# A change to a kernel

A Trainium2 kernel in Tile for eight cores. Each change is traced through the code before it is run; then its result is given, and at the end why.

## The inputs

From the reference program:

~~~python
kernel_name = 'mk_adj_ffn_d2_adj_r2_d70013'
~~~

The reference program's inputs, by name, type and shape, before any split over the cores:

~~~text
x: bfloat16 [128, 64, 128]
adj: bfloat16 [64, 64]
L0_gnn_W1: bfloat16 [128, 128]
L0_gnn_b1: bfloat16 [128]
L0_gnn_W2: bfloat16 [128, 128]
L0_gnn_b2: bfloat16 [128]
L0_ffn_Wg: bfloat16 [128, 8]
L0_ffn_bg: bfloat16 [8]
L0_ffn_W1: bfloat16 [8, 128, 512]
L0_ffn_b1: bfloat16 [8, 512]
L0_ffn_W2: bfloat16 [8, 512, 128]
L0_ffn_b2: bfloat16 [8, 128]
L1_gnn_Wg0: bfloat16 [128, 128]
L1_gnn_bg0: bfloat16 [128]
L1_gnn_Wg1: bfloat16 [128, 128]
L1_gnn_bg1: bfloat16 [128]
L1_gnn_Wih: bfloat16 [4, 512, 128]
L1_gnn_Whh: bfloat16 [4, 512, 128]
L1_gnn_bih: bfloat16 [4, 512]
L1_gnn_bhh: bfloat16 [4, 512]
L1_ffn_W1: bfloat16 [128, 512]
L1_ffn_b1: bfloat16 [512]
L1_ffn_Wg: bfloat16 [512, 8]
L1_ffn_bg: bfloat16 [8]
L1_ffn_Wd: bfloat16 [8, 512, 128]
L1_ffn_bd: bfloat16 [8, 128]
~~~

## The kernel

This version passes the check below. Parts that the changes do not touch are left out, as marked.

~~~python
import itertools
import concourse.bass as bass
from concourse import mybir
F32 = mybir.dt.float32
BF = mybir.dt.bfloat16
F16 = mybir.dt.float16
I32 = mybir.dt.int32
A = mybir.AluOpType
AF = mybir.ActivationFunctionType
X = mybir.AxisListType.X
SC = 15.0
KP = 0.4
N = 64
F1 = 64
F2 = 16
class Eig:
    def __init__(self, tc, adj, sb, ps, ps2, bg=None):
        self.tc, self.nc, self.adj, self.sb, self.ps, self.ps2 = tc, tc.nc, adj, sb, ps, ps2
        self.bg = []
        self.cs = ps2
    def work(self, n=1):
        for _ in range(n):
            for g in self.bg:
                next(g, None)
    def t(self, shape, dt=F32, name=None):
        pool = self.sb if name[:3] in ("st_", "ct_") or name == "e_TMP" else self.cs
        return pool.tile(shape, dt, name=name)
    def p(self, shape, tag, pool=None, dt=F32):
        tg, bufs = {"cps": ("A", 2), "ccp": ("B", 1), "sps": ("S", 2), "cnt1": ("N", 1), "cnt": ("C", 2), "tr": ("C", 2)}[tag]
        t = self.ps.tile([128, 512], F32, name=tag, tag=tg, bufs=bufs)
        return t[0 : shape[0], 0 : shape[1]]
    def consts(self):
        nc = self.nc
        self.zb = self.t([128, 320], BF, name="c_zb")
        nc.vector.memset(self.zb[:], 0.0)
        self.mh = self.t([128, 1], name="c_mh")
        nc.vector.memset(self.mh[:], -0.5)
        ones = self.t([128, 128], name="c_ones")
        nc.vector.memset(ones[:], 1.0)
        idf = self.t([128, 128], name="c_idf")
        nc.gpsimd.affine_select(out=idf[:], in_=ones[:], pattern=[[-1, 128]], compare_op=A.is_equal, fill=0.0, base=0, channel_multiplier=1)
        idb = self.t([128, 128], BF, name="c_idb")
        nc.vector.tensor_copy(idb[:], idf[:])
        self.ones, self.idf, self.idb = ones, idf, idb
        rowi = self.t([128, 64], name="c_rowi")
        nc.gpsimd.iota(rowi[:], pattern=[[1, 64]], base=0, channel_multiplier=0, allow_small_or_imprecise_dtypes=True)
        pid = self.t([128, 1], name="c_pid")
        nc.gpsimd.iota(pid[:], pattern=[[0, 1]], base=0, channel_multiplier=1, allow_small_or_imprecise_dtypes=True)
        self.rowi, self.pidx = rowi, pid
        half = self.t([128, 64], name="c_half")
        nc.gpsimd.memset(half[:], 0.5)
        self.half = half
        self.mh64 = self.t([128, 64], name="c_mh64")
        nc.gpsimd.memset(self.mh64[:], -0.5)
        kp = self.t([128, 64], name="c_kp")
        kpi = self.t([128, 64], name="c_kpi")
        nc.vector.memset(kp[:], -1.0 / KP)
        nc.vector.memset(kp[:, 0:1], 1.0)
        nc.vector.memset(kpi[:], -KP)
        nc.vector.memset(kpi[:, 0:1], 1.0)
        z = self.t([128, 64], name="c_z")
        nc.vector.memset(z[:], 0.0)
        self.zero = z
        kps = self.t([128, 64], name="c_kps")
        kpis = self.t([128, 64], name="c_kpis")
        nc.vector.tensor_tensor_scan(kps[:], kp[:], z[:], 1.0, A.mult, A.add)
        nc.vector.tensor_tensor_scan(kpis[:], kpi[:], z[:], 1.0, A.mult, A.add)
        self.kps, self.kpis = kps, kpis
        sh = self.t([128, 128], BF, name="c_sh")
        nc.gpsimd.memset(sh[:], 0.0)
        nc.gpsimd.affine_select(out=sh[:], in_=sh[:], pattern=[[-1, 128]], compare_op=A.not_equal, fill=1.0, base=0, channel_multiplier=1)
        nc.gpsimd.affine_select(out=sh[:], in_=sh[:], pattern=[[-1, 128]], compare_op=A.not_equal, fill=-1.0, base=1, channel_multiplier=1)
        self.sh = sh
        fold = self.t([128, 64], BF, name="c_fold")
        nc.vector.tensor_tensor(out=fold[:], in0=idf[:, 0:64], in1=idf[:, 64:128], op=A.add)
        self.fold = fold
        rep = self.t([128, 128], BF, name="c_rep")
        nc.vector.memset(rep[:], 0.0)
        nc.vector.tensor_copy(rep[0:64, 0:64], idf[0:64, 0:64])
        nc.vector.tensor_copy(rep[0:64, 64:128], idf[0:64, 0:64])
        self.rep = rep
        jc = self.t([128, 1], name="c_jc")
        nc.vector.tensor_copy(jc[:], pid[:])
        nc.vector.tensor_scalar(jc[64:128, :], pid[64:128, :], -64.0, None, A.add)
        self.jc = jc
    def setup(self):
        nc = self.nc
        ab = self.ab
        af = self.t([64, 64], name="s_af")
        nc.vector.tensor_copy(af[:], ab[:])
        sps = self.p([128, 64], "cps")
        nc.tensor.matmul(sps[0:64, :], lhsT=ab[:], rhs=self.idb[0:64, 0:64], start=True, stop=False)
        nc.tensor.matmul(sps[0:64, :], lhsT=self.idb[0:64, 0:64], rhs=ab[:], start=False, stop=True)
        S = self.t([64, 64], name="s_S")
        rs = self.t([64, 1], name="s_rs")
        nc.vector.tensor_copy(S[:], sps[0:64, :])
        nc.vector.tensor_reduce(out=rs[:], in_=S[:], axis=X, op=A.add)
        dg = self.t([64, 1], name="s_dg")
        junk = self.t([64, 64], name="s_junk")
        nc.vector.tensor_tensor_reduce(out=junk[:], in0=af[:], in1=self.idf[0:64, 0:64], scale=1.0, scalar=0.0, op0=A.mult, op1=A.add, accum_out=dg[:])
        deg = self.t([64, 1], name="s_deg")
        nc.vector.tensor_tensor(out=deg[:], in0=rs[:], in1=dg[:], op=A.subtract)
        mask = self.t([64, 1], name="s_mask")
        nc.vector.tensor_scalar(mask[:], deg[:], 0.0, None, A.is_gt)
        degc = self.t([64, 1], name="s_degc")
        nc.vector.tensor_scalar(degc[:], deg[:], 1e-30, None, A.max)
        d = self.t([64, 1], name="s_d")
        nc.gpsimd.tensor_tensor(out=d[:], in0=degc[:], in1=self.mh[0:64, :], op=A.pow)
        nc.vector.tensor_tensor(out=d[:], in0=d[:], in1=mask[:], op=A.mult)
        M1 = self.t([64, 64], name="s_M1")
        nc.vector.tensor_scalar(M1[:], S[:], d[:], SC / 2, A.mult, A.mult)
        mps = self.p([128, 64], "cps")
        nc.tensor.matmul(mps[0:64, :], lhsT=M1[:], rhs=self.idf[0:64, 0:64], start=True, stop=True)
        im = self.t([64, 1], name="s_im")
        nc.vector.tensor_scalar(im[:], mask[:], -SC, SC, A.mult, A.add)
        M = self.t([64, 64], name="s_M")
        nc.vector.tensor_scalar(M[:], mps[0:64, :], d[:], None, A.mult)
        nc.vector.scalar_tensor_tensor(out=M[:], in0=self.idf[0:64, 0:64], scalar=im[:], in1=M[:], op0=A.mult, op1=A.add)
        self.M = M
        self.bound = (S, d, im)
    def grid(self):
        nc = self.nc
        S, d, im = self.bound
        G = 64 * F1
        ra = self.t([64, 1], name="s_ra")
        bn = self.t([64, 1], name="s_bn")
        bnd = self.t([128, 1], name="s_bnd")
        lam0 = self.t([64, F1], name="s_lam0")
        lam = self.t([64, F1], name="s_lam")
        pb = self.t([128, F2], name="s_pb")
        nc.gpsimd.iota(lam0[:], pattern=[[1, F1]], base=0, channel_multiplier=F1, allow_small_or_imprecise_dtypes=True)
        nc.gpsimd.iota(pb[:], pattern=[[1, F2]], base=0, channel_multiplier=0, allow_small_or_imprecise_dtypes=True)
        nc.gpsimd.tensor_scalar(lam0[:], lam0[:], 2.0 / G, 1.0 / G - 1.0, A.mult, A.add)
        nc.gpsimd.tensor_scalar(pb[:], pb[:], 2.0 / (G * F2), 1.0 / (G * F2), A.mult, A.add)
        self.probe = pb
        nc.vector.tensor_reduce(out=ra[:], in_=S[:], axis=X, op=A.add, apply_absolute_value=True)
        yield 1
        nc.gpsimd.tensor_tensor(out=bn[:], in0=ra[:], in1=d[:], op=A.mult)
# ... lines 139 to 153 left out
    def lanczos(self):
        nc = self.nc
        w = F1
        RC = self.t([64, 64], name="l_RC")
        AL = self.t([64, 64], name="l_AL")
        S = self.t([64, 64], name="l_S")
        IS = self.t([64, 64], name="l_IS")
        nal = self.t([64, 64], name="t_nal")
        b = self.t([64, 64], name="t_b")
        B = self.t([64, 64], name="l_B")
        nc.vector.tensor_copy(B[:], self.M[:])
        nc.vector.tensor_copy(RC[:, 0:1], self.idf[0:64, 0:1])
        R = [self.t([64, 64], name="l_R%d" % i) for i in range(2)]
# ... lines 167 to 174 left out
        P = self.t([64, (N + 1) * w], name="st_Pa")
        Sg = self.t([64, (N + 1) * w], BF, name="ct_sa")
        Sp = self.t([64, N * w], BF, name="ct_pa")
        LA = [self.t([64, w], name="l_LA%d" % i) for i in range(2)]
        UU = [self.t([64, w], name="l_UU%d" % i) for i in range(2)]
# ... lines 180 to 202 left out
        def grid_count(c):
            for i in range(ends[c - 1] if c else 0, ends[c]):
                nc.tensor.matmul(cnt[:], lhsT=self.idb[0:64, 0:64], rhs=Sp[:, i * w : (i + 1) * w], start=(i == 0), stop=(i == N - 1))
        def tables(k):
            nc.vector.tensor_scalar(nal[:, k : k + 1], AL[:, k : k + 1], -KP, None, A.mult)
            if k > 0:
                nc.vector.tensor_tensor(out=b[:, k - 1 : k], in0=S[:, k : k + 1], in1=IS[:, k - 1 : k], op=A.mult)
        def lu_op():
            if lu is not None:
                next(lu, None)
# ... lines 213 to 257 left out
    def tables(self):
        nc = self.nc
        sqS = self.t([64, 64], name="t_sqS")
        nc.gpsimd.tensor_tensor(out=sqS[:], in0=self.IS[:], in1=self.mh64[0:64, :], op=A.pow)
        self.sqS = sqS
        tp = self.t([64, 64], name="t_tp")
        nc.gpsimd.tensor_tensor(out=tp[:], in0=self.kps[0:64, :], in1=self.IS[:], op=A.mult)
        self.tp = tp
    def sturm(self, lam, nal, b, w, lhsT):
        nc = self.nc
        P = self.t([128, (N + 1) * w], name="st_Pb")
# ... lines 269 to 272 left out
        LA = [self.t([128, w], name="st_la%d" % i) for i in range(4)]
        UU = [self.t([128, w], name="st_uu%d" % i) for i in range(2)]
# ... lines 275 to 300 left out
    def eigenvalues(self):
        nc = self.nc
        w = F1
        G = 64.0 * w
# ... lines 305 to 311 left out
        E = self.t([64, 128], BF, name="e_E")
# ... lines 313 to 318 left out
        D = self.t([64, w + 1], BF, name="e_D")
# ... lines 320 to 330 left out
        F = F2
# ... lines 332 to 353 left out
        W = self.t([128, F], name="e_W")
# ... lines 355 to 361 left out
        PS = self.t([128, 64], name="e_PS")
        TMP = self.t([128, 64 * F], name="e_TMP")
# ... lines 364 to 366 left out
    def vectors(self):
        nc = self.nc
        PS = self.PS
# ... lines 370 to 381 left out
        nc.vector.tensor_tensor_scan(cs[:, 1:65], oh[:], oh[:], 0.0, A.add, A.max)
        le = self.t([64, 64], mybir.dt.uint8, name="v_le")
        nc.vector.tensor_scalar(le[:], cs[:, 0:64], 0.5, None, A.is_lt)
        P1 = self.t([64, 64], name="v_P1")
# ... lines 386 to 393 left out
        C = self.t([64, 64], name="v_C")
# ... lines 395 to 397 left out
        V = self.t([64, 64], name="v_V")
# ... lines 399 to 406 left out
    def ludet(self):
# ... lines 408 to 413 left out
        Z = self.t([32, 32], name="u_Z")
# ... lines 415 to 420 left out
        DD = self.t([32, 2], name="u_DD")
# ... lines 422 to 441 left out
    def signs(self):
        nc = self.nc
        V = self.V
# ... lines 445 to 449 left out
        nc.vector.tensor_tensor(out=u[:, 0:2], in0=u[:, 0:2], in1=dps[:], op=A.mult)
        mk = self.t([64, 2], mybir.dt.uint8, name="g_mk")
        ua = self.t([64, 2], name="g_ua")
        nc.scalar.activation(out=ua[:], in_=u[:, 0:2], func=AF.Abs)
# ... lines 454 to 461 left out
    def transpose(self, src, name):
        nc = self.nc
        ps = self.p([64, 64], "tr")
        nc.tensor.matmul(ps[:], lhsT=src, rhs=self.idf[0:64, 0:64], start=True, stop=True)
        o = self.t([64, 64], name=name)
        nc.vector.tensor_copy(o[:], ps[:])
        return o
    def refine(self):
        nc = self.nc
        RT = self.transpose(self.RC[:], "r_RT")
        CT = self.transpose(self.C[:], "r_CT")
        ups = self.p([64, 64], "tr")
        nc.tensor.matmul(ups[:], lhsT=RT[:], rhs=CT[:], start=True, stop=True)
        U = self.t([64, 64], name="r_U")
        nc.vector.tensor_copy(U[:], ups[:])
        ups2 = self.p([64, 64], "tr")
        nc.tensor.matmul(ups2[:], lhsT=CT[:], rhs=RT[:], start=True, stop=True)
        UT = self.t([64, 64], name="r_UT")
        nc.vector.tensor_copy(UT[:], ups2[:])
        mps = self.p([64, 64], "tr")
        nc.tensor.matmul(mps[:], lhsT=self.M[:], rhs=U[:], start=True, stop=True)
        MU = self.t([64, 64], name="r_MU")
        nc.vector.tensor_scalar(MU[:], mps[:], KP, None, A.mult)
        lps = self.p([64, 64], "tr")
        nc.tensor.matmul(lps[:], lhsT=self.lj[0:64, :].to_broadcast([64, 64]), rhs=self.idf[0:64, 0:64], start=True, stop=True)
        lr = self.t([64, 64], name="r_lr")
        nc.vector.tensor_copy(lr[:], lps[:])
        Di = self.t([64, 64], name="r_Di")
        idn = self.idf[0:64, 0:64]
        nc.vector.scalar_tensor_tensor(out=Di[:], in0=lr[:], scalar=self.lj[0:64, :], in1=idn, op0=A.subtract, op1=A.add)
        nc.vector.reciprocal(Di[:], Di[:])
        nc.vector.tensor_tensor(out=Di[:], in0=Di[:], in1=idn, op=A.subtract)
        gps = self.p([64, 64], "tr")
        nc.tensor.matmul(gps[:], lhsT=U[:], rhs=U[:], start=True, stop=True)
        Gn = self.t([64, 64], name="r_G")
        nc.vector.tensor_tensor(out=Gn[:], in0=idn, in1=gps[:], op=A.subtract)
        sps = self.p([64, 64], "tr")
        nc.tensor.matmul(sps[:], lhsT=U[:], rhs=MU[:], start=True, stop=True)
        lg = self.t([64, 64], name="r_lg")
        nc.vector.tensor_tensor(out=lg[:], in0=lr[:], in1=Gn[:], op=A.mult)
        E = self.t([64, 64], name="r_E")
        nc.vector.tensor_tensor(out=E[:], in0=sps[:], in1=lg[:], op=A.add)
        nc.vector.tensor_tensor(out=E[:], in0=E[:], in1=Di[:], op=A.mult)
        nc.vector.tensor_scalar(Gn[:], Gn[:], 0.5, 1.0, A.mult, A.add)
        nc.vector.tensor_tensor(out=Gn[:], in0=Gn[:], in1=idn, op=A.mult)
        nc.vector.tensor_tensor(out=E[:], in0=E[:], in1=Gn[:], op=A.add)
        up = self.p([64, 64], "tr")
        nc.tensor.matmul(up[:], lhsT=UT[:], rhs=E[:], start=True, stop=True)
        upT = self.p([64, 64], "tr")
        nc.tensor.matmul(upT[:], lhsT=E[:], rhs=UT[:], start=True, stop=True)
        return up, upT
    def solve1(self):
        self.setup()
        self.lanczos()
        self.work(1000)
    def solve2(self):
        self.eigenvalues()
        for _ in self.lu:
            pass
        self.vectors()
        self.signs()
        return self.refine()
T = 8
def input_shard_spec():
    return {"x": (("core_a", "core_b", "hbm"), None, None)}
GO = (1, 0, 2, 3)
class Net:
    def __init__(self, tc, ins, out, sb, ps):
        self.tc, self.nc, self.ins, self.out, self.sb, self.ps = tc, tc.nc, ins, out, sb, ps
        self.sb2 = None
        self.nb = {}
    def t(self, shape, dt=F32, name=None, bufs=None):
        pool = self.sb2 or self.sb
        return pool.tile(shape, dt, name=name, tag=name, bufs=bufs or 1)
    def pt(self, tag):
        return self.ps.tile([128, 512], F32, name="ps" + tag, tag=tag, bufs=self.nb.get(tag, 2))
    def load(self):
        nc, ins = self.nc, self.ins
        self.eig = Eig(self.tc, ins["adj"], self.ep, self.ps, self.sb, None)
        self.eig.ab = self.t([64, 64], BF, name="s_ab")
        nc.sync.dma_start(out=self.eig.ab[:], in_=ins["adj"])
        xb = self.t([128, T, 128], BF, name="xb")
        q = [nc.sync, nc.sync, nc.sync]
        xr = ins["x"].rearrange("(t b) n f -> t (b n) f", b=2)
        for t in range(T):
            q[1].dma_start(out=xb[:, t, :], in_=xr[t])
        self.xb = xb
        ww = self.t([128, 2, 128], BF, name="ww")
        q[1].dma_start(out=ww[:, 0, :], in_=ins["L0_gnn_W1"])
        q[1].dma_start(out=ww[:, 1, :], in_=ins["L0_gnn_W2"][:, :])
        cols = self.t([37, 128], BF, name="cols")
        q[1].dma_start(out=cols[0:1, :], in_=ins["L0_gnn_b1"].unsqueeze(0))
        q[1].dma_start(out=cols[1:33, :], in_=ins["L0_ffn_b1"].rearrange("e (c p) -> (e c) p", p=128))
        self.lbT = self.t([128, 4, 128], BF, name="lbT")
        nc.gpsimd.memset(self.lbT[:], 0.0)
        q[1].dma_start(out=self.lbT[0:4, :, :], in_=ins["L1_gnn_bih"].rearrange("e (g q) -> g e q", q=128))
        q[1].dma_start(out=self.lbT[4:8, :, :], in_=ins["L1_gnn_bhh"].rearrange("e (g q) -> g e q", q=128))
        q[1].dma_start(out=cols[33:37, :], in_=ins["L1_ffn_b1"].rearrange("(c p) -> c p", p=128))
        rows = self.t([1, 400], BF, name="rows")
        o = 0
        for n, m in (("L0_gnn_b2", 128), ("L1_gnn_bg0", 128), ("L1_gnn_bg1", 128), ("L0_ffn_bg", 8), ("L1_ffn_bg", 8)):
            q[1].dma_start(out=rows[:, o : o + m], in_=ins[n].unsqueeze(0))
            o += m
        b2 = self.t([8, 2, 128], BF, name="b2")
        q[1].dma_start(out=b2[:, 0, :], in_=ins["L0_ffn_b2"][:, :])
        q[1].dma_start(out=b2[:, 1, :], in_=ins["L1_ffn_bd"][:, :])
        gw = self.t([128, 8], BF, name="gw")
        q[1].dma_start(out=gw[:], in_=ins["L0_ffn_Wg"][:, :])
        wg = self.t([128, 2, 128], BF, name="wg")
        q[1].dma_start(out=wg[:, 0, :], in_=ins["L1_gnn_Wg0"][:, :])
        q[1].dma_start(out=wg[:, 1, :], in_=ins["L1_gnn_Wg1"][:, :])
        self.wih = self.t([128, 16, 128], BF, name="wih")
        q[2].dma_start(out=self.wih[:], in_=ins["L1_gnn_Wih"].rearrange("e (c p) f -> p (e c) f", p=128))
        self.whh = self.t([128, 16, 128], BF, name="whh")
        q[2].dma_start(out=self.whh[:], in_=ins["L1_gnn_Whh"].rearrange("e (c p) f -> p (e c) f", p=128))
        self.w1 = self.t([128, 8, 512], BF, name="w1")
        q[2].dma_start(out=self.w1[:], in_=ins["L0_ffn_W1"].rearrange("e d h -> d e h"))
        self.w2 = self.t([128, 8, 4, 128], BF, name="w2")
        q[2].dma_start(out=self.w2[:], in_=ins["L0_ffn_W2"].rearrange("e (c p) d -> p e c d", p=128))
        self.fw1 = self.t([128, 512], BF, name="fw1")
        q[2].dma_start(out=self.fw1[:], in_=ins["L1_ffn_W1"][:, :])
        self.fwg = self.t([128, 4, 8], BF, name="fwg")
        q[2].dma_start(out=self.fwg[:], in_=ins["L1_ffn_Wg"].rearrange("(c p) e -> p c e", p=128))
        self.wd = self.t([128, 8, 4, 128], BF, name="wd")
        q[2].dma_start(out=self.wd[:], in_=ins["L1_ffn_Wd"].rearrange("e (c p) d -> p e c d", p=128))
        self.ww, self.cols, self.rows, self.b2, self.gw, self.wg = ww, cols, rows, b2, gw, wg
    def pre(self):
        nc = self.nc
        xh = self.t([128, T, 128], name="xh")
        for h in range(2):
            yield from self.ln(self.xb, xh, h, nc.gpsimd)
        self.xh = xh
        wwf = self.t([128, 2, 128], name="wwf")
        nc.gpsimd.tensor_copy(wwf[:], self.ww[:])
        self.wwf = wwf
        yield 1
        self.gwf = self.t([128, 8], name="gwf")
        nc.gpsimd.tensor_copy(self.gwf[:], self.gw[:])
        yield 1
        self.wgf = self.t([128, 2, 128], name="wgf")
        nc.gpsimd.tensor_copy(self.wgf[:], self.wg[:])
        yield 1
        self.b2f = self.t([8, 2, 128], name="b2f")
        nc.gpsimd.tensor_copy(self.b2f[:], self.b2[:])
        yield 1
    def pre2(self):
        nc = self.nc
        idb = self.eig.idb
        for _ in range(14):
            yield 1
        c = self.pt("D")
        nc.tensor.matmul(c[:, 0:37], lhsT=self.cols[0:37, :], rhs=idb[0:37, 0:37], start=True, stop=True)
        yield 1
        col = self.t([128, 37], name="col")
        nc.scalar.copy(out=col[:], in_=c[:, 0:37])
        self.col = col
        tmp = self.t([128, 4], name="indt")
        nc.gpsimd.tensor_tensor(out=tmp[:], in0=idb[:, 0:4], in1=idb[:, 4:8], op=A.add)
        nc.gpsimd.tensor_scalar(tmp[:, 2:3], tmp[:, 2:3], 2.0, None, A.mult)
        self.ind = self.t([128, 4, 128], BF, name="ind")
        for k, g in enumerate(GO):
            nc.gpsimd.tensor_copy(self.ind[:, k, :], tmp[:, g : g + 1].to_broadcast([128, 128]))
        p = self.pt("D")
        nc.tensor.matmul(p[:, 0:400], lhsT=self.ob[:], rhs=self.rows[:], start=True, stop=True)
        yield 1
        self.bro = self.t([128, 400], name="bro")
        nc.scalar.copy(out=self.bro[:], in_=p[:, 0:400])
        yield 1
        ab = self.eig.ab
        bd = self.t([128, 128], name="bda")
        nc.gpsimd.memset(bd[:], 0.0)
        p = self.pt("D")
        nc.tensor.matmul(p[0:64, 0:64], lhsT=ab[:], rhs=idb[0:64, 0:64], start=True, stop=True)
        yield 1
        nc.scalar.copy(out=bd[0:64, 0:64], in_=p[0:64, 0:64])
        nc.scalar.copy(out=bd[64:128, 64:128], in_=p[0:64, 0:64])
        self.bda = bd
        yield 1
        self.wT = []
        for nm, src in (("wihT", self.wih), ("whhT", self.whh)):
            o = self.t([128, 16, 128], BF, name=nm)
            for g in range(4):
                p = self.pt("D")
                for k in range(4):
                    nc.tensor.matmul(p[:, k * 128 : k * 128 + 128], lhsT=src[:, g * 4 + k, :], rhs=idb[:], start=True, stop=True)
                    if k % 2:
                        yield 1
                pv = p[:].rearrange("p (t f) -> p t f", f=128)
                sc = 1.0 if nm == "wihT" else 0.5
                nc.scalar.activation(out=o[:, g * 4 : g * 4 + 4, :], in_=pv, func=AF.Copy, scale=sc)
                nc.scalar.activation(out=o[:, g * 4 + 2, :], in_=p[:, 256:384], func=AF.Copy, scale=2 * sc)
                yield 1
            self.wT.append(o)
        xh, wwf = self.xh, self.wwf
        xT = self.t([128, T * 128], name="xT")
        y = self.t([128, T, 128], name="y")
        for h in range(2):
            yield from self.tr32(xh, h, [(nc.scalar, xT)])
        for h in range(2):
            p = self.pt("D")
            for t in range(4):
                tt = h * 4 + t
                nc.tensor.matmul(p[:, t * 128 : t * 128 + 128], lhsT=xT[:, tt * 128 : tt * 128 + 128], rhs=wwf[:, 0, :], start=True, stop=True)
                yield 2
            nc.scalar.copy(out=y[:, h * 4 : h * 4 + 4, :], in_=p[:].rearrange("p (t f) -> p t f", f=128))
            yield 1
        self.y, self.xT = y, xT
    def ln(self, x, xh, h, eng=None):
        nc = self.nc
        st = self.t([128, 4, 6], name="ln_st", bufs=2)
        mv = self.t([128, 4, 2], name="ln_mv", bufs=2)
        for t in range(4):
            nc.vector.bn_stats(out=st[:, t, :], in_=x[:, h * 4 + t, :])
            yield 1
        for t in range(4):
            nc.vector.bn_aggr(out=mv[:, t, :], in_=st[:, t, :])
            yield 1
        rs = self.t([128, 4], name="ln_rs", bufs=2)
        nc.gpsimd.tensor_scalar(rs[:], mv[:, :, 1], 1e-5, None, A.add)
        nc.gpsimd.tensor_tensor(out=rs[:], in0=rs[:], in1=self.mhalf[:], op=A.pow)
        for t in range(4):
            (eng or nc.vector).tensor_scalar(xh[:, h * 4 + t, :], x[:, h * 4 + t, :], mv[:, t, 0:1], rs[:, t : t + 1], A.subtract, A.mult)
            yield 1
    def tr32(self, xh, h, outs):
        nc = self.nc
        p = self.pt("D")
        for t in range(4):
            nc.tensor.matmul(p[:, t * 128 : t * 128 + 128], lhsT=xh[:, h * 4 + t, :], rhs=self.eig.idf[:], start=True, stop=True)
            yield 2
        for eng, o in outs:
            if eng is nc.scalar:
                eng.copy(out=o[:, h * 512 : h * 512 + 512], in_=p[:])
            else:
                eng.tensor_copy(o[:, h * 512 : h * 512 + 512], p[:])
        yield 1
    def run(self, g):
        for _ in g:
            pass
    def lnh(self, x, h, tag):
        nc = self.nc
        st = self.t([128, 4, 6], name="ln_st%d" % h)
        mv = self.t([128, 4, 2], name="ln_mv%d" % h)
        xh = self.t([128, 4, 128], name="xh_%d" % h)
        for t in range(4):
            nc.vector.bn_stats(out=st[:, t, :], in_=x[:, t, :])
        for t in range(4):
            nc.vector.bn_aggr(out=mv[:, t, :], in_=st[:, t, :])
        rs = self.t([128, 4], name="ln_rs%d" % h)
        nc.gpsimd.tensor_scalar(rs[:], mv[:, :, 1], 1e-5, None, A.add)
        nc.gpsimd.tensor_tensor(out=rs[:], in0=rs[:], in1=self.mhalf[:], op=A.pow)
        yield
        for t in range(4):
            nc.vector.tensor_scalar(xh[:, t, :], x[:, t, :], mv[:, t, 0:1], rs[:, t : t + 1], A.subtract, A.mult)
        yield
        p = self.pt(tag)
        for t in range(4):
            nc.tensor.transpose(p[:, t * 128 : t * 128 + 128], xh[:, t, :], self.eig.idf[:])
        yield
        return p
    def gnn0pre(self, up, upT):
        nc = self.nc
        bu = self.t([128, 128], name="bu")
        but = self.t([128, 128], name="but")
        nc.gpsimd.memset(bu[:], 0.0)
        nc.gpsimd.memset(but[:], 0.0)
        nc.vector.tensor_copy(bu[0:64, 0:64], up)
        nc.scalar.copy(out=bu[64:128, 64:128], in_=up)
        nc.vector.tensor_copy(but[0:64, 0:64], upT)
        nc.scalar.copy(out=but[64:128, 64:128], in_=upT)
        self.bu, self.but = bu, but
    def rowb(self, i):
        return self.bro[:, i * 128 : i * 128 + 128].unsqueeze(1).to_broadcast([128, 4, 128])
    def row8(self, i):
        return self.bro[:, 384 + i * 8 : 392 + i * 8].unsqueeze(1).to_broadcast([128, 4, 8])
    def gnn0(self, h):
        nc = self.nc
        hT = self.t([128, 512], name="g_h%d" % h)
        o = self.t([128, 4, 128], name="g_o%d" % h)
        p = self.pt("A")
        for t in range(4):
            nc.tensor.matmul(p[:, t * 128 : t * 128 + 128], lhsT=self.y[:, h * 4 + t, :], rhs=self.bu[:], start=True, stop=True)
        nc.scalar.activation(out=hT[:], in_=p[:], func=AF.Relu, bias=self.col[:, 0:1])
        yield
        p = self.pt("B")
        for t in range(4):
            nc.tensor.matmul(p[:, t * 128 : t * 128 + 128], lhsT=hT[:, t * 128 : t * 128 + 128], rhs=self.wwf[:, 1, :], start=True, stop=True)
        nc.vector.tensor_tensor(out=o[:], in0=p[:].rearrange("p (t f) -> p t f", f=128), in1=self.rowb(0), op=A.add)
        yield
        p = self.pt("A")
        for t in range(4):
            nc.tensor.matmul(p[:, t * 128 : t * 128 + 128], lhsT=self.but[:], rhs=o[:, t, :], start=True, stop=True)
        nc.vector.tensor_tensor(out=self.X[h][:], in0=self.xb[:, h * 4 : h * 4 + 4, :], in1=p[:].rearrange("p (t f) -> p t f", f=128), op=A.add)
    def bias_acc(self, w, i, h):
        nc = self.nc
        wT = self.t([8, 512], name="wTt%d" % h, bufs=1)
        p = self.pt("E")
        for t in range(4):
            nc.tensor.transpose(p[0:8, t * 128 : t * 128 + 128], w[:, t, :], self.eig.idf[:])
        nc.scalar.copy(out=wT[:], in_=p[0:8, :])
        p = self.pt("E")
        for t in range(4):
            nc.tensor.matmul(p[:, t * 128 : t * 128 + 128], lhsT=wT[:, t * 128 : t * 128 + 128], rhs=self.b2f[:, i, :], start=True, stop=True)
        xs = self.X[h][:]
        nc.vector.tensor_tensor(out=xs, in0=xs, in1=p[:].rearrange("p (t f) -> p t f", f=128), op=A.add)
    def bc(self, ap):
        return ap.unsqueeze(2).to_broadcast([128, 4, 8])
    def gate0(self, h):
        nc = self.nc
        yield
        p = yield from self.lnh(self.X[h], h, "E")
        zT = self.t([128, 512], name="zT_%d" % h)
        z16 = self.t([128, 512], F16, name="z16_%d" % h)
        nc.scalar.copy(out=zT[:], in_=p[:])
        nc.vector.tensor_copy(z16[:], p[:])
        yield
        lp = self.pt("E")
        for t in range(4):
            nc.tensor.matmul(lp[:, t * 8 : t * 8 + 8], lhsT=zT[:, t * 128 : t * 128 + 128], rhs=self.gwf[:], start=True, stop=True)
        lg = self.t([128, 4, 8], name="lg%d" % h)
        nc.vector.tensor_tensor(out=lg[:], in0=lp[:, 0:32].rearrange("p (t e) -> p t e", e=8), in1=self.row8(0), op=A.add)
        yield
        m8 = self.t([128, 4, 8], name="m8%d" % h)
        for t in range(4):
            nc.vector.max(out=m8[:, t, :], in_=lg[:, t, :])
        df = self.t([128, 4], name="df%d" % h)
        nc.vector.tensor_tensor(out=df[:], in0=m8[:, :, 0], in1=m8[:, :, 1], op=A.subtract)
        ww = self.t([128, 2, 4], name="w12%d" % h)
        nc.scalar.activation(out=df[:], in_=df[:], func=AF.Tanh, scale=0.5)
        w = self.t([128, 4, 8], name="w_e%d" % h)
        wb = self.t([128, 4, 8], name="w_b%d" % h)
        nc.vector.tensor_tensor(out=w[:], in0=lg[:], in1=self.bc(m8[:, :, 0]), op=A.is_equal)
        nc.vector.tensor_tensor(out=wb[:], in0=lg[:], in1=self.bc(m8[:, :, 1]), op=A.is_equal)
        nc.vector.tensor_scalar(ww[:, 0, :], df[:], 0.5, 0.5, A.mult, A.add)
        nc.vector.tensor_scalar(ww[:, 1, :], df[:], -0.5, 0.5, A.mult, A.add)
        nc.vector.tensor_tensor(out=w[:], in0=w[:], in1=self.bc(ww[:, 0, :]), op=A.mult)
        nc.vector.tensor_tensor(out=wb[:], in0=wb[:], in1=self.bc(ww[:, 1, :]), op=A.mult)
        nc.vector.tensor_tensor(out=w[:], in0=w[:], in1=wb[:], op=A.add)
        return z16, w
    def ffn0(self, h, z16, w):
        nc = self.nc
        Xh = self.X[h]
        Hs = {}
        def first(e, c):
            if c == 0:
                Hs[e] = self.t([128, 4, 512], F16, name="H", bufs=4)
            p = self.pt("A")
            nc.tensor.matmul(p[:], lhsT=self.w1[:, e, c * 128 : c * 128 + 128], rhs=z16[:], start=True, stop=True)
            nc.scalar.activation(out=Hs[e][:, c, :], in_=p[:], func=AF.Gelu, bias=self.col[:, 1 + e * 4 + c : 2 + e * 4 + c])
        for c in range(4):
            first(0, c)
            yield
        for e in range(8):
            H = Hs[e]
            p = self.pt("B")
            for t in range(4):
                if e < 7:
                    first(e + 1, t)
                for c in range(4):
                    nc.tensor.matmul(p[:, t * 128 : t * 128 + 128], lhsT=H[:, c, t * 128 : t * 128 + 128], rhs=self.w2[:, e, c, :], start=(c == 0), stop=(c == 3))
                yield
            for t in range(4):
                nc.vector.scalar_tensor_tensor(out=Xh[:, t, :], in0=p[:, t * 128 : t * 128 + 128], scalar=w[:, t, e : e + 1], in1=Xh[:, t, :], op0=A.mult, op1=A.add)
            if e == 1:
                self.bias_acc(w, 0, h)
    def gnn1(self, h):
        nc = self.nc
        p = yield from self.lnh(self.X[h], h, "D")
        zT = self.t([128, 512], name="zT_%d" % h)
        nc.scalar.copy(out=zT[:], in_=p[:])
        y = self.t([128, 4, 128], name="s_y%d" % h)
        h1 = self.t([128, 512], name="s_h%d" % h)
        hv = self.t([128, 512], F16, name="s_hv%d" % h)
        src = zT
        for l in range(2):
            p = self.pt("D")
            for t in range(4):
                nc.tensor.matmul(p[:, t * 128 : t * 128 + 128], lhsT=src[:, t * 128 : t * 128 + 128], rhs=self.wgf[:, l, :], start=True, stop=True)
            nc.vector.tensor_tensor(out=y[:], in0=p[:].rearrange("p (t f) -> p t f", f=128), in1=self.rowb(1 + l), op=A.add)
            yield
            p = self.pt("D")
            for t in range(4):
                nc.tensor.matmul(p[:, t * 128 : t * 128 + 128], lhsT=y[:, t, :], rhs=self.bda[:], start=True, stop=True)
            nc.scalar.activation(out=(hv if l else h1)[:], in_=p[:], func=AF.Relu)
            src = h1
            yield
        return hv
    def lstm(self, h, hvt):
        nc = self.nc
        hv = hvt[:].rearrange("p (b t) -> p b t", t=64)
        wih, whh = self.wT
        M = 128
        st = lambda out, in0, k, in1, o0, o1: nc.vector.scalar_tensor_tensor(out=out, in0=in0, scalar=k, in1=in1, op0=o0, op1=o1)
        def cell(p, nw, b0, nb):
            n = nb * nw
            C = hh = None
            for t in range(p):
                ps = self.ps.tile([128, 4, M], F32, name="psL", tag="L", bufs=2)
                g = self.t([128, 4, M], name="lg_%d" % h, bufs=4)
                x = hv[:, b0 : b0 + nb, t : (nw - 1) * p + t + 1 : p]
                k0 = 0 if t else 1
                nc.tensor.matmul(ps[:, k0:4, 0:n], lhsT=self.lbT[:, p - 1, :], rhs=self.ind[:, k0:4, 0:n], start=True, stop=False)
                for k in range(k0, 4):
                    nc.tensor.matmul(ps[:, k, 0:n].rearrange("q (b w) -> q b w", w=nw), lhsT=wih[:, (p - 1) * 4 + GO[k], :], rhs=x, start=False, stop=(t == 0 and k == 3))
                if t:
                    for k in range(4):
                        nc.tensor.matmul(ps[:, k, 0:n], lhsT=whh[:, (p - 1) * 4 + GO[k], :], rhs=hh[:, 0:n], start=False, stop=(k == 3))
                nc.scalar.activation(out=g[:, k0:4, 0:n], in_=ps[:, k0:4, 0:n], func=AF.Tanh, scale=0.5)
                yield
                a = self.t([128, M], name="la_%d" % h, bufs=4)
                st(a[:, 0:n], g[:, 1, 0:n], 1.0, g[:, 2, 0:n], A.add, A.mult)
                if t > 0:
                    b = self.t([128, M], name="lb_%d" % h, bufs=4)
                    st(b[:, 0:n], g[:, 0, 0:n], 1.0, C[:, 0:n], A.add, A.mult)
                    st(a[:, 0:n], b[:, 0:n], 0.5, a[:, 0:n], A.mult, A.add)
                C = a
                th = self.t([128, M], name="lth_%d" % h, bufs=4)
                nc.scalar.activation(out=th[:, 0:n], in_=C[:, 0:n], func=AF.Tanh, scale=0.5)
                if t < p - 1:
                    hh = self.t([128, M], F16, name="lhh_%d" % h, bufs=4)
                    st(hh[:, 0:n], g[:, 3, 0:n], 1.0, th[:, 0:n], A.add, A.mult)
                else:
                    so = self.t([128, M], name="lso_%d" % h, bufs=4)
                    nc.gpsimd.tensor_scalar(so[:, 0:n], g[:, 3, 0:n], 0.5, 0.5, A.mult, A.add)
                    o = hv[:, b0 : b0 + nb, p - 1 : (nw - 1) * p + p : p]
                    r = lambda v: v[:, 0:n].rearrange("q (b w) -> q b w", w=nw)
                    nc.vector.tensor_tensor(out=o, in0=r(so), in1=r(th), op=A.mult)
                yield
        def chain(b0, nb):
            for p in range(1, 5):
                nw = 64 // p
                m = max(1, -(-nb * nw // M))
                for i in range(m):
                    yield from cell(p, nw, b0 + i * nb // m, nb // m)
        run = [chain(0, 4), chain(4, 4)]
        while run:
            for c in list(run):
                if next(c, 0) == 0:
                    run.remove(c)
                yield
        p = self.pt("D")
        for t in range(4):
            nc.tensor.matmul(p[:, t * 128 : t * 128 + 128], lhsT=hvt[:, t * 128 : t * 128 + 128], rhs=self.eig.idb[:], start=True, stop=True)
        xs = self.X[h][:]
        nc.vector.tensor_tensor(out=xs, in0=xs, in1=p[:].rearrange("p (t f) -> p t f", f=128), op=A.add)
    def ffn1(self, h):
        nc = self.nc
        p = yield from self.lnh(self.X[h], h, "E")
        z16 = self.t([128, 512], F16, name="z16_%d" % h)
        nc.vector.tensor_copy(z16[:], p[:])
        H = self.t([128, 4, 512], F16, name="H", bufs=4)
        for c in range(4):
            p = self.pt("A")
            nc.tensor.matmul(p[:], lhsT=self.fw1[:, c * 128 : c * 128 + 128], rhs=z16[:], start=True, stop=True)
            nc.scalar.activation(out=H[:, c, :], in_=p[:], func=AF.Gelu, bias=self.col[:, 33 + c : 34 + c])
            yield
        lp = self.pt("E")
        for t in range(4):
            for c in range(4):
                nc.tensor.matmul(lp[:, t * 8 : t * 8 + 8], lhsT=H[:, c, t * 128 : t * 128 + 128], rhs=self.fwg[:, c, :], start=(c == 0), stop=(c == 3))
        lg = self.t([128, 4, 8], name="lgb%d" % h)
        yield
        mx = self.t([128, 4], name="mxb%d" % h)
        lv = lp[:, 0:32].rearrange("p (t e) -> p t e", e=8)
        nc.vector.tensor_tensor(out=lg[:], in0=lv, in1=self.row8(1), op=A.add)
        nc.vector.tensor_reduce(out=mx[:], in_=lg[:], axis=X, op=A.max)
        nc.vector.tensor_tensor(out=lg[:], in0=lg[:], in1=self.bc(mx[:]), op=A.subtract)
        th = self.t([128, 4, 8], name="thb%d" % h)
        nc.scalar.activation(out=th[:], in_=lg[:], func=AF.Tanh, scale=0.5)
        dn = self.t([128, 4, 8], name="dnb%d" % h)
        nc.vector.tensor_scalar(dn[:], th[:], -1.0, 1.0, A.mult, A.add)
        nc.vector.reciprocal(dn[:], dn[:])
        nc.vector.scalar_tensor_tensor(out=dn[:], in0=th[:], scalar=1.0, in1=dn[:], op0=A.add, op1=A.mult)
        sm = self.t([128, 4], name="smb%d" % h)
        nc.vector.tensor_reduce(out=sm[:], in_=dn[:], axis=X, op=A.add)
        nc.vector.reciprocal(sm[:], sm[:])
        w = self.t([128, 4, 8], name="w_f%d" % h)
        nc.vector.tensor_scalar(w[:], lg[:], 0.0, None, A.is_ge)
        nc.vector.tensor_tensor(out=w[:], in0=w[:], in1=self.bc(sm[:]), op=A.mult)
        yield
        self.bias_acc(w, 1, h)
        yield
        Xh = self.X[h]
        for pr in range(2):
            xo = self.t([128, 2, 128], BF, name="xo%d%d" % (h, pr))
            for t in (2 * pr, 2 * pr + 1):
                for eb in range(2):
                    p = self.pt("B")
                    for c in range(4):
                        nc.tensor.matmul(p[:].rearrange("p (e f) -> p e f", f=128), lhsT=H[:, c, t * 128 : t * 128 + 128], rhs=self.wd[:, eb * 4 : eb * 4 + 4, c, :], start=(c == 0), stop=(c == 3))
                    for k in range(4):
                        e = eb * 4 + k
                        nc.vector.scalar_tensor_tensor(out=Xh[:, t, :] if e < 7 else xo[:, t - 2 * pr, :], in0=p[:, k * 128 : k * 128 + 128], scalar=w[:, t, e : e + 1], in1=Xh[:, t, :], op0=A.mult, op1=A.add)
                    yield
            self.send(h * 2 + pr, xo)
    def send(self, i, xo):
        nc = self.nc
        ev = self.t([128, 8, 256], BF, name="ev%d" % i)
        mine = xo[:].rearrange("p t f -> p (t f)")
        with self.tc.collective(replica_groups=[list(range(8))], shared_outs=[ev[:]], sems=1) as cc:
            (recv,) = cc.sems
            cc.remote_dma_broadcast_einops(ev[:], mine, remote_sem=recv, repeat="R p f -> S p R f")
            cc.wait_inc(recv, 16, acquire=[ev[:]])
        ov = self.out.rearrange("(r q t b) n f -> q r (b n) t f", r=8, q=4, b=2)
        for r in range(8):
            (nc.sync, nc.sync)[r % 2].dma_start(out=ov[i, r], in_=ev[:, r, :].rearrange("p (t f) -> p t f", f=128))
    def go(self):
        nc = self.nc
        self.ep = self.tc.tile_pool(name="ep", bufs=1)
# ... lines 970 to 976 left out
        PS = lambda n: self.tc.tile_pool(name=n, bufs=2, space=bass.MemoryType.PSUM)
# ... lines 978 to 984 left out
        with self.tc.tile_pool(name="sb2", bufs=1) as self.sb2:
# ... lines 986 to 990 left out
    def mix(self, a, b, na, nb):
        live, res, ca, cb = [True, True], [None, None], 0, 0
        while live[0] or live[1]:
            i = 0 if live[0] and (not live[1] or ca * nb <= cb * na) else 1
            try:
                next((a, b)[i])
            except StopIteration as r:
                live[i], res[i] = False, r.value
            ca, cb = ca + (i == 0), cb + (i == 1)
        return res
    def all(self, g):
        return self.mix(g, iter(()), 1, 1)[0]
    def head(self, h):
        yield from self.gnn0(h)
        return (yield from self.gate0(h))
    def rec(self, h):
        hv = yield from self.gnn1(h)
        yield from self.lstm(h, hv)
    def rest(self):
        self.X = [self.t([128, 4, 128], name="X%d" % h) for h in range(2)]
        g0 = self.all(self.head(0))
        g1 = self.mix(self.head(1), self.ffn0(0, *g0), 1, 3)[0]
        self.all(self.rec(0))
        self.all(self.ffn0(1, *g1))
        self.all(self.rec(1))
        self.all(self.ffn1(0))
        self.all(self.ffn1(1))
        self.dbg()
    def man1(self, *e):
        return self.tc.manual_schedule(engines={getattr(mybir.EngineType, k) for k in e})
    def man(self):
        E = mybir.EngineType
        return self.tc.manual_schedule(engines={E.PE, E.DVE, E.Activation, E.Pool})
    def dbg(self):
        pass
def kernel(tc, ins, outs):
    nc = tc.nc
    with tc.tile_pool(name="sb", bufs=1) as sb:
        full = lambda v: v[tuple(slice(None) for _ in v.shape)]
        Net(tc, {k: full(v) for k, v in ins.items()}, full(outs[0]), sb, None).go()
~~~

## The check

Each version is built for the chip and then run in the instruction-level simulator with its race detector on. The run must end, and the outputs must be finite and agree with the reference within bounds. A version can fail by a data race, a semaphore race, a deadlock, NaN or inf, wrong values, a read of memory that it has not written, or a refusal by the build. The simulator fills memory that was never written with NaN and refuses most reads of bytes that still belong to an earlier tile. Tile gives a tile its slot at its first write; tiles of one tag take their slots in the order in which the code first writes them, while other ready work may be reordered; a deadlock over slots is found when the kernel is built. The race detector takes semaphore waits and drains, with what follows from them, as order. Queue order serves between TensorE's matmuls and transposes, except in the row-tile case below; on another engine it does not order a compute instruction's write after an earlier compute instruction's read, whatever the distance. It also counts as data races, when nothing orders them, two engines on one PSUM bank and 32-partition quadrant, reads included; two matmuls from different row tiles of one tiling mode into one bank and quadrant; and two Pool instructions in which different Q7 cores both read or both write the same 16 partitions, the cores being counted from each operand's start partition. A wait on an engine's compute instruction covers its earlier compute instructions. Most reads of SBUF or PSUM bytes last written under another tensor's name are refused, padding included.

## Change 1, to the kernel above

~~~diff
--- before.py
+++ after.py
@@ -4,6 +4,7 @@
 F32 = mybir.dt.float32
 BF = mybir.dt.bfloat16
 F16 = mybir.dt.float16
+FR = mybir.dt.float32r
 I32 = mybir.dt.int32
 A = mybir.AluOpType
 AF = mybir.ActivationFunctionType
@@ -594,11 +595,13 @@
         wwf = self.t([128, 2, 128], name="wwf")
         nc.gpsimd.tensor_copy(wwf[:], self.ww[:])
         self.wwf = wwf
+        self.wwr = self.t([128, 128], FR, name="wwr")
+        nc.gpsimd.tensor_copy(self.wwr[:], self.ww[:, 1, :])
         yield 1
         self.gwf = self.t([128, 8], name="gwf")
         nc.gpsimd.tensor_copy(self.gwf[:], self.gw[:])
         yield 1
-        self.wgf = self.t([128, 2, 128], name="wgf")
+        self.wgf = self.t([128, 2, 128], FR, name="wgf")
         nc.gpsimd.tensor_copy(self.wgf[:], self.wg[:])
         yield 1
         self.b2f = self.t([8, 2, 128], name="b2f")
@@ -628,8 +631,8 @@
         nc.scalar.copy(out=self.bro[:], in_=p[:, 0:400])
         yield 1
         ab = self.eig.ab
-        bd = self.t([128, 128], name="bda")
-        nc.gpsimd.memset(bd[:], 0.0)
+        bd = self.t([128, 128], FR, name="bda")
+        nc.gpsimd.memset(bd[:].bitcast(F32), 0.0)
         p = self.pt("D")
         nc.tensor.matmul(p[0:64, 0:64], lhsT=ab[:], rhs=idb[0:64, 0:64], start=True, stop=True)
         yield 1
@@ -654,7 +657,7 @@
             self.wT.append(o)
         xh, wwf = self.xh, self.wwf
         xT = self.t([128, T * 128], name="xT")
-        y = self.t([128, T, 128], name="y")
+        y = self.t([128, T, 128], FR, name="y")
         for h in range(2):
             yield from self.tr32(xh, h, [(nc.scalar, xT)])
         for h in range(2):
@@ -720,10 +723,10 @@
         return p
     def gnn0pre(self, up, upT):
         nc = self.nc
-        bu = self.t([128, 128], name="bu")
-        but = self.t([128, 128], name="but")
-        nc.gpsimd.memset(bu[:], 0.0)
-        nc.gpsimd.memset(but[:], 0.0)
+        bu = self.t([128, 128], FR, name="bu")
+        but = self.t([128, 128], FR, name="but")
+        nc.gpsimd.memset(bu[:].bitcast(F32), 0.0)
+        nc.gpsimd.memset(but[:].bitcast(F32), 0.0)
         nc.vector.tensor_copy(bu[0:64, 0:64], up)
         nc.scalar.copy(out=bu[64:128, 64:128], in_=up)
         nc.vector.tensor_copy(but[0:64, 0:64], upT)
@@ -735,8 +738,8 @@
         return self.bro[:, 384 + i * 8 : 392 + i * 8].unsqueeze(1).to_broadcast([128, 4, 8])
     def gnn0(self, h):
         nc = self.nc
-        hT = self.t([128, 512], name="g_h%d" % h)
-        o = self.t([128, 4, 128], name="g_o%d" % h)
+        hT = self.t([128, 512], FR, name="g_h%d" % h)
+        o = self.t([128, 4, 128], FR, name="g_o%d" % h)
         p = self.pt("A")
         for t in range(4):
             nc.tensor.matmul(p[:, t * 128 : t * 128 + 128], lhsT=self.y[:, h * 4 + t, :], rhs=self.bu[:], start=True, stop=True)
@@ -744,7 +747,7 @@
         yield
         p = self.pt("B")
         for t in range(4):
-            nc.tensor.matmul(p[:, t * 128 : t * 128 + 128], lhsT=hT[:, t * 128 : t * 128 + 128], rhs=self.wwf[:, 1, :], start=True, stop=True)
+            nc.tensor.matmul(p[:, t * 128 : t * 128 + 128], lhsT=hT[:, t * 128 : t * 128 + 128], rhs=self.wwr[:], start=True, stop=True)
         nc.vector.tensor_tensor(out=o[:], in0=p[:].rearrange("p (t f) -> p t f", f=128), in1=self.rowb(0), op=A.add)
         yield
         p = self.pt("A")
@@ -826,10 +829,10 @@
     def gnn1(self, h):
         nc = self.nc
         p = yield from self.lnh(self.X[h], h, "D")
-        zT = self.t([128, 512], name="zT_%d" % h)
+        zT = self.t([128, 512], FR, name="zR_%d" % h)
         nc.scalar.copy(out=zT[:], in_=p[:])
-        y = self.t([128, 4, 128], name="s_y%d" % h)
-        h1 = self.t([128, 512], name="s_h%d" % h)
+        y = self.t([128, 4, 128], FR, name="s_y%d" % h)
+        h1 = self.t([128, 512], FR, name="s_h%d" % h)
         hv = self.t([128, 512], F16, name="s_hv%d" % h)
         src = zT
         for l in range(2):
~~~

### Trace

1. The hunks in order.
   - `FR` names `float32r`.
   - `pre`: a new tile `wwr` [128,128] FR, written by Pool from `self.ww[:, 1, :]`; `wgf` becomes FR.
   - `pre2`: `bda` becomes FR and its memset goes through `.bitcast(F32)`; `y` becomes FR.
   - `gnn0pre`: `bu` and `but` become FR, memsets bitcast.
   - `gnn0`: `g_h`, `g_o` become FR; the second matmul reads `wwr`.
   - `gnn1`: `zT` becomes FR under tag `zR_%d`; `s_y`, `s_h` become FR.
   - No semaphore, PSUM tag, bank or loop bound is altered.

2. Is a matmul left with one FR and one F32 operand?
   - `gnn0` first: `lhsT=self.y[...]` FR, `rhs=self.bu[:]` FR.
   - `gnn0` second: `hT` FR, `self.wwr[:]` FR.
   - `gnn0` third: `self.but[:]` FR, `o[:, t, :]` FR.
   - `gnn1`, l=0: `src=zT` FR, `self.wgf[:, 0, :]` FR; then `y` FR and `self.bda[:]` FR.
   - `gnn1`, l=1: `src=h1` FR, `wgf[:, 1, :]` FR; then again `y` and `bda`.
   
   The reverse question is whether an F32 matmul still reads a converted tile. `pre2` uses `xT` F32 with `wwf[:, 0, :]` F32. `gate0` uses `zT_%d` F32 with `gwf` F32. `bias_acc` uses `wT` and `b2f`, both F32. All six changed products are paired.

3. Who writes each FR tile, and in which dtype?
   - `y`: `nc.scalar.copy(out=y[...], in_=p[...])`, output FR.
   - `hT`: ScalarE Relu, output FR. `o`: VectorE add, output FR.
   - `zT`: ScalarE copy. `s_y`: VectorE add. `h1`: ScalarE Relu when l=0.
   - At l=1 the Relu goes to `hv`, still F16 and read by the LSTM and the bf16-identity matmul as before.
   - `wwr`, `wgf`: Pool copies from bf16 tiles in SBUF, so Pool touches no PSUM.
   - `bda`, `bu`, `but`: diagonal quarters by copies with FR output; off-diagonal quarters by the memset.
   
   An FR element is 4 bytes, so strides and starts keep their alignment. Every output into FR is in SBUF; PSUM tiles stay F32.

4. Could `nc.gpsimd.memset(bd[:].bitcast(F32), 0.0)` leave a gap, or count as another tensor? The view covers the same tile: 128 partitions by 512 bytes. Equal element sizes keep the shape [128,128]. The later copies fill [0:64, 0:64] and [64:128, 64:128]; the other two quarters keep zero, whose bit pattern is the same in F32 and FR. The access remains under the tile's own name, so the dependency from memset to copies to matmul stands. One open point is whether a builder check insists that every producer of an FR matmul operand has an FR output. The Trainium skill does not say so; it remains a build risk for three memsets, not a finding.

5. Is `wwr` written before its first read, in full? `nc.gpsimd.tensor_copy(self.wwr[:], self.ww[:, 1, :])` moves 128 elements on 128 partitions, all of the [128,128] tile. The source half comes from `q[1].dma_start(out=ww[:, 1, :], in_=ins["L0_gnn_W2"][:, :])`, so it holds W2, the same matrix that `wwf[:, 1, :]` held. `gnn0` runs in `rest`, while `pre` is consumed as a generator; the new line stands between the `wwf` copy and its `yield 1`, so any consumer that reached `self.wwf` past that yield has also set `self.wwr`. The yield count is unchanged.

6. Neighbours on Pool: the `wwf` copy, then the `wwr` copy, then `gwf`. Both first copies read `ww` from partition 0, so Q7 core k reads partitions 16k to 16k+15 in each. No two different cores meet on the same partitions, and the destinations are distinct tiles. This closes as a race question.

7. Does the new tag `zR_%d` upset slot order? Previously `gnn1(0)` waited for the slot of `gate0(0)`'s `zT_0`. Now `zR_0` and `zR_1` have a slot each, with one allocation each: `rec(0)` and `rec(1)` call `gnn1` once per h. No second `zR` tile waits for a release, so one wait for each `h` disappears and no cycle is added. `gate0` still reads its own `zT_%d` with one tile per tag.

8. Space. Growth per partition: `wwr` 512 plus 2 × 2048 for `zR` = 4608 bytes.
   - The printed tiles of `load`, `pre`, `pre2` and `gnn0pre` come to about 67,900 bytes.
   - Those of `rest` come to about 109,200: `H` 16384, `lg_` 16384, `la`/`lb`/`lth`/`lso` 16384, `ev` 16384, with the remainder in 2–4 KiB pairs.
   - Eig tiles are mostly 256 to 512 bytes, roughly 20,000, partly left out.
   
   The sum is near 202,000 after the change against about 208 KiB = 212,992 usable by the Trainium skill's SBUF page, if the `ep` pool is closed before `rest`. The lines of `go` that settle that are omitted. The estimate leaves around 11,000 bytes, so a refusal for space does not follow.

9. Are the FR matmul shapes legal? Moving width is 128 columns, contraction 128 rows, output 128 partitions at column t*128; four fill one 2 KiB bank exactly. The Trainium skill's PSUM page says float32r matmuls force the column group mask, but silicon clears only written quadrants. Here all four quadrants are written, so that has no consequence. Each column block is a complete product with `start=True, stop=True`, so clearing the bank's bits for t=1 loses no data of t=0.

10. Does reduced precision break values? `bda`, `wgf` and `wwr` hold bf16-sourced values, which any rounding coarser than fp32 but finer than bf16 keeps. Rounding therefore falls on `y`, `bu`, `but`, `hT`, `o`, `zT`, `s_y` and `h1`.
    - `gnn1` feeds an F16 `hv`, so its error there is of comparable size to what that store already has.
    - `gnn0` feeds X and the top-2 choice in `gate0`: the comparison itself stays F32, but a near tie may choose another expert. The error would have to exceed a gap between the second and third logit, on a few tokens at most; the bound of the check is not shown.
    
    The eigenvector calculation itself, `refine` included, stays F32; only the final copies `bu` and `but` are rounded. This is a residual risk.

11. Weighing. No race, slot cycle or unwritten read follows from the changes. The remaining doubts are a builder rule on producers of FR operands (the bitcast memsets) and a gate flip through the rounded `gnn0`. Neither follows from the printed lines. The riskiest new access is the read of the zero quarters of `bda`, `bu` and `but` as FR, closed by the memset over the same tile with an identical zero pattern. The forecast is a pass.

Verdict before the run: it passes the check (chance of passing: 71 in 100).

### Result

The version passed the check.

## Why change 1 passed

A near version was refused by the build:

~~~text
AssertionError: memset: ap has dtype dt.float32r, which MEMSET cannot write (the compiler back end fails NEFF generation with NCC_IXCG864, an ISA check); memset a float32 bitcast of the access pattern instead, ap.bitcast(dt.float32), which fills it with the constant's float32 bits (a float32r matmul truncates the low 12 mantissa bits of whatever the tile holds)
~~~

From that version to this one:

~~~diff
--- before.py
+++ after.py
@@ -633,5 +633,5 @@
         ab = self.eig.ab
         bd = self.t([128, 128], FR, name="bda")
-        nc.gpsimd.memset(bd[:], 0.0)
+        nc.gpsimd.memset(bd[:].bitcast(F32), 0.0)
         p = self.pt("D")
         nc.tensor.matmul(p[0:64, 0:64], lhsT=ab[:], rhs=idb[0:64, 0:64], start=True, stop=True)
@@ -726,6 +726,6 @@
         bu = self.t([128, 128], FR, name="bu")
         but = self.t([128, 128], FR, name="but")
-        nc.gpsimd.memset(bu[:], 0.0)
-        nc.gpsimd.memset(but[:], 0.0)
+        nc.gpsimd.memset(bu[:].bitcast(F32), 0.0)
+        nc.gpsimd.memset(but[:].bitcast(F32), 0.0)
         nc.vector.tensor_copy(bu[0:64, 0:64], up)
         nc.scalar.copy(out=bu[64:128, 64:128], in_=up)
~~~

The easiest place to break was the zero fill of the three tiles that became `float32r`: `bda`, `bu` and `but`. Their off-diagonal quarters are written by the memset alone, and each whole tile is then a matmul operand. The near version wrote `nc.gpsimd.memset(bd[:], 0.0)`, and likewise for `bu` and `but`. The build refused it: the access pattern "has dtype dt.float32r, which MEMSET cannot write".

The rule comes from that message, which also names the accepted form, a float32 bitcast. `nc.gpsimd.memset(bd[:].bitcast(F32), 0.0)` and its two siblings use that form. The bytes are those of the same tile, and zero has the same bits in both dtypes, so the truncation of the low 12 mantissa bits that the message mentions leaves it zero.

The other FR tiles are filled by copies, adds and activations, and the passing build accepted those. Both operands of each of the five matmul lines concerned are FR, `hT` with `self.wwr[:]` among them. `wwr` is filled in full in `pre` from `self.ww[:, 1, :]`, the bf16 W2. The tag `zR_%d` leaves `gate0`'s F32 `zT_%d` alone. The bf16-sourced weights lose nothing to the truncation; the reduced precision of the other FR operands, `bu` and `but` among them, stayed inside the check's bounds, as the run shows.

On a chip. No chip run of this version is shown, and a pass in the simulator leaves that open.

The trace in hindsight. Step 4 found the place: the memset is legal through its F32 view, though the dtype rule behind it was missing and was left as a "build risk for three memsets". The message closes that door for this form.

Step 2's "All six changed products are paired" holds if six counts the distinct pairs of tiles. The code has five matmul lines, and for each `h` and `t` the l loop makes them seven products, 3 in `gnn0` and 4 in `gnn1`, with `y` and `bda` paired twice; every one has two FR operands.

Step 8 rested on left-out lines of `go` and on an estimate of the Eig tiles; the build settles that the space suffices. Its growth, 512 + 2 × 2048 = 4608 bytes, holds.

Step 10's doubt about the gate and the bounds is settled by the pass for these inputs.

To carry over. When a tile that a memset fills becomes `float32r`, check that the memset writes it through a float32 bitcast, and that both operands of every matmul reading it changed dtype together.
